# A change to a kernel

A Trainium2 kernel in raw Bass. Each change is traced through the code before it is run; then its result is given, and at the end why.

## The inputs

From the reference program:

~~~python
kernel_name = 'mk_gnn_resnorm_d4_gnn_r32_5cd20b'
~~~

The reference program's inputs, by name, type and shape:

~~~text
x: float32 [3125, 64]
src: int32 [103125]
dst: int32 [103125]
edge_attr_3: float32 [103125, 3]
edge_attr_32: float32 [103125, 32]
L0_gnn_W1: float32 [64, 64]
L0_gnn_a_src1: float32 [4, 16]
L0_gnn_a_dst1: float32 [4, 16]
L0_gnn_b1: float32 [64]
L0_gnn_W2: float32 [64, 64]
L0_gnn_a_src2: float32 [1, 64]
L0_gnn_a_dst2: float32 [1, 64]
L0_gnn_b2: float32 [64]
L1_gnn_q1_w: float32 [64, 64]
L1_gnn_q1_b: float32 [64]
L1_gnn_k1_w: float32 [64, 64]
L1_gnn_k1_b: float32 [64]
L1_gnn_v1_w: float32 [64, 64]
L1_gnn_v1_b: float32 [64]
L1_gnn_e1_w: float32 [32, 64]
L1_gnn_s1_w: float32 [64, 64]
L1_gnn_s1_b: float32 [64]
L1_gnn_q2_w: float32 [64, 64]
L1_gnn_q2_b: float32 [64]
L1_gnn_k2_w: float32 [64, 64]
L1_gnn_k2_b: float32 [64]
L1_gnn_v2_w: float32 [64, 64]
L1_gnn_v2_b: float32 [64]
L1_gnn_e2_w: float32 [32, 64]
L1_gnn_s2_w: float32 [64, 64]
L1_gnn_s2_b: float32 [64]
L1_gnn_skip_w: float32 [128, 64]
L1_gnn_skip_b: float32 [64]
L2_gnn_Wd1: float32 [3, 64]
L2_gnn_bd1: float32 [64]
L2_gnn_g1: float32 [64]
L2_gnn_b1: float32 [64]
L2_gnn_Wd2: float32 [64, 64]
L2_gnn_bd2: float32 [64]
L2_gnn_g2: float32 [64]
L2_gnn_b2: float32 [64]
L2_gnn_W1: float32 [64, 64]
L2_gnn_W2: float32 [64, 64]
L2_gnn_W3: float32 [64, 64]
~~~

## The kernel

This version passes the check below. Parts that the changes do not touch are left out, as marked.

~~~python
import numpy as np
import concourse.bass as bass
from concourse import mybir
from contextlib import ExitStack
N, E, D = 3125, 103125, 64
NP, NT = 125, 25
T = 128
J = 4
W = J * T
G = 102
U = 3
B = 6
assert B % U == 0 and G % B == 0
S = G * W
EP = 2 * S
TILES = EP // T
BIG = 1.0e30
OOB = 1.0e6
EPS = 1e-5
DE = 32
MLP_IN = ["gat1", "gat2"]
KINDS = ["gat1", "gat2", "tc1", "tc2", "pt", "gc1", "gc2"]
CI, CB, CM, CN = 0, 128, 256, 320
CE, CO = CN + NT, CN + NT + 128
CW = CO + 128
def shape_constants():
    c = np.zeros((128, CW), np.float32)
    c[:, CI:CI + 128] = np.eye(128)
    c[:64, CB:CB + 64] = 1
    c[64:, CB + 64:CB + 128] = 1
    for k in range(2):
        c[k::2, CE + 128 * k:CE + 128 * k + 128] = np.eye(128)[k::2]
    f = np.arange(64)
    c[:64, CM:CM + 64] = f[:, None] // 16 == f[None, :] // 16
    c[:NP, CN:CN + NT] = np.arange(N).reshape(NP, NT)
    return c
def build(nc, a):
    f32, bf16, i32 = mybir.dt.float32, mybir.dt.bfloat16, mybir.dt.int32
    ALU, ACT, AX = mybir.AluOpType, mybir.ActivationFunctionType, mybir.AxisListType.X
# ... lines 40 to 42 left out
    def sb(name, shape, dt=f32):
        return ctx.enter_context(nc.sbuf_tensor(name, shape, dt))
    def dram(name, shape, dt=f32):
        return nc.dram_tensor(name, shape, dt, kind="Internal").ap()
    sems = {}
    def sem(name):
        if name not in sems:
            sems[name] = ctx.enter_context(nc.semaphore(name))
        return sems[name]
    def need(eng, name, value):
        if not isinstance(value, int) or value > 0:
            eng.wait_ge(sem(name), value)
    with ctx:
# ... lines 56 to 68 left out
        X = sb("X", [NP, NT, D])
        H = sb("H", [NP, NT, D])
        scratch = [sb(f"scratch{i}", [128, NT, D]) for i in range(3)]
        tmp, SK = [t[0:NP] for t in scratch[0:2]], scratch[2][0:NP]
        TT = sb("TT", [128, NT, 256])
        R = sb("R", [NP, NT, 128])
# ... lines 75 to 110 left out
        M = [sb(f"M{i}", [128, W + 1]) for i in range(U)]
# ... lines 112 to 116 left out
        O = [sb(f"O{i}", [128, 2, J, 128]) for i in range(U)]
        O3 = [o[:, :, :, 0:64] for o in O]
        mg = sb("mg", [128, 3])
        mgb = sb("mgb", [64, 3])
        mw = sb("mw", [64, 6])
        parity = sb("parity", [64, 2])
        ps = [ctx.enter_context(nc.psum_tensor(f"ps{i}", [128, 512], f32)) for i in range(8)]
        pX, pS, pV, pR, pN, pD = ps[0], ps[1], ps[2:5], ps[5], ps[6], ps[7]
        flat = lambda t: t.rearrange("p t c -> p (t c)")
        bc = lambda t: t.unsqueeze(2).to_broadcast([NP, NT, 64])
        class Chain:
            def __init__(self, name):
                self.eng, self.sem, self.n = None, sem(name), 0
            def __call__(self, instruction):
                self.n += 1
                instruction.then_inc(self.sem, 1)
                self.eng.wait_ge(self.sem, self.n)
        node_chain = Chain("vector_chain")
        def dve_chain(dve):
            node_chain.eng = dve
            return node_chain
        MG = G // 2
        LAG = 7
        K = 2 * J
        BATCHES = G // U + 1
        LATE = [m for m in range(G, 2 * (MG - 1) + LAG + 1) if m % 2]
        assert MG % U == 0 and len(LATE) == U and LAG >= 2 * U + 1
        mu = mspread = pR
        mv = pV[2][:, 0:U * K]
        rootT = pV[2][0:U * K, 128:256]
        parts = lambda t: [t[:, :, :].rearrange("p t c -> p (t c)")[:, W * j:W * j + W] for j in range(3)]
        ring = parts(scratch[0]) + parts(scratch[1])
        first = parts(scratch[2])
        second = [t[:, :] for t in ea]
        early = h1T[0:64, :, :].rearrange("p t c -> p (t c)")
        mx = [early[0:7, W * j:W * j + W] for j in range(U)]
        picks = early[0:U * K, U * W:U * W + 64 * U * K]
        msq = sb("msq", [128, W])
        root = sb("root", [128, U * K])
        roots = sb("roots", [U * K, 128])
        def mlp_here(it, m):
            return not isinstance(it, int) or m in LATE or (0 <= m < G and not (m % 2 and m < LAG))
        def mlp_before(kind, it, m):
            m = m // 2 if m < LAG else G - U + LATE.index(m) if m in LATE else m - U
            return G * order(kind) + B * it + m
        def mlp_done(kind, it, m):
            return mlp_before(kind, it, m) + 1
        def mlp_group(it, m):
            return (m - LAG * (m % 2)) // 2
        def mlp_lap(kind, it, b):
            return MG // U * order(kind) + it + b // U
        def batch_before(kind, it, i):
            return BATCHES * order(kind) + B // U * it + i
        def batch_layers(it, i):
            return LATE if i == BATCHES - 1 else [m for m in range(U * i, U * i + U) if mlp_here(it, m)]
        def batch_columns(m):
            return (BATCHES - 1, K * LATE.index(m)) if m in LATE else (m // U, K * (m % U))
        def mlp_load(sp, kind, it, c):
            b = c // 2
            q = b % U
            if b >= U or order(kind) > 0:
                sp.wait_ge(sem("mlp_products"), mlp_done(kind, it, c - 2 * U))
            g = MG * order(kind) + B // 2 * it + b
            sp.dma_start(mx[q][0:6, :], a["ea3"][ds(g, 1), :, :].rearrange("a p j -> p (a j)")) \
                .then_inc(sem(f"mlp_in{q}"), 16)
        def mlp_product(pe, kind, it, m):
            b = mlp_group(it, m)
            if m % 2:
                pe.wait_ge(sem("mlp_gelus"), mlp_done(kind, it, m - LAG))
                w, x = wd2[:, :], first[b % U]
            else:
                pe.wait_ge(sem(f"mlp_in{b % U}"), 16 * (mlp_lap(kind, it, b) + 1))
                w, x = wd1[:, :], mx[b % U]
            need(pe, "mlp_kept", mlp_before(kind, it, m))
            pe.matmul(mu[:, :], w, x, start=True, stop=True).then_inc(sem("mlp_products"), 1)
        def mlp_keep(act, kind, it, m):
            act.wait_ge(sem("mlp_products"), mlp_done(kind, it, m))
            u = ring[m % (2 * U)]
            act.activation(u, mu[:, :], ACT.Identity, bias=pv4[:, 2 if m % 2 else 5:3 if m % 2 else 6]) \
                .then_inc(sem("mlp_kept"), 1)
            act.wait_ge(sem("mlp_kept"), mlp_done(kind, it, m))
            need(act, "mlp_variances", mlp_before(kind, it, m))
            act.activation(msq[:, :], u, ACT.Square).then_inc(sem("mlp_squared"), 1)
        def mlp_variance(pe, kind, it, m):
            i, column = batch_columns(m)
            pe.wait_ge(sem("mlp_squared"), mlp_done(kind, it, m))
            need(pe, "mlp_logged", batch_before(kind, it, i))
            need(pe, "mlp_roots_kept", batch_before(kind, it, i) - (m < G and m % U == 0))
            for j in range(J):
                last = pe.matmul(mv[:, column + 2 * j:column + 2 * j + 2], msq[:, T * j:T * j + T],
                                 bones[:, 0:128:64], start=True, stop=True)
            last.then_inc(sem("mlp_variances"), 1)
        def batch_roots(act, kind, it, i):
            n = batch_before(kind, it, i)
            act.wait_ge(sem("mlp_variances"), mlp_done(kind, it, batch_layers(it, i)[-1]))
            need(act, "mlp_roots_turned", n)
            act.activation(root[:, :], mv, ACT.Ln, bias=epsc[:, :], scale=1.0 / D).then_inc(sem("mlp_logged"), 1)
            act.wait_ge(sem("mlp_logged"), n + 1)
            act.activation(root[:, :], root[:, :], ACT.Exp, scale=-0.5).then_inc(sem("mlp_rooted"), 1)
        def batch_turn(pe, kind, it, i):
            n = batch_before(kind, it, i)
            pe.wait_ge(sem("mlp_rooted"), n + 1)
            need(pe, "mlp_roots_kept", n)
            pe.transpose(rootT, root[:, :], ident).then_inc(sem("mlp_roots_turned"), 1)
        def batch_keep(dve, kind, it, i):
            dve.wait_ge(sem("mlp_roots_turned"), batch_before(kind, it, i) + 1)
            need(dve, "mlp_spread", mlp_before(kind, it, batch_layers(it, i)[0]))
            dve.tensor_copy(roots[:, :], rootT).then_inc(sem("mlp_roots_kept"), 1)
        def mlp_spread(pe, kind, it, m, product):
            i, row = batch_columns(m)
            pe.wait_ge(sem("mlp_roots_kept"), batch_before(kind, it, i) + 1)
            pe.wait_ge(sem("mlp_kept"), mlp_done(kind, it, product))
            need(pe, "mlp_scaled", mlp_before(kind, it, m))
            for j in range(J):
                r = row + 2 * j
                last = pe.matmul(mspread[:, T * j:T * j + T], picks[:, 64 * r:64 * r + 128], roots[:, :],
                                 start=True, stop=True)
            last.then_inc(sem("mlp_spread"), 1)
        def mlp_scale(dve, kind, it, m):
            u = ring[m % (2 * U)]
            dve.wait_ge(sem("mlp_spread"), mlp_done(kind, it, m))
            dve.tensor_tensor(u, u, mspread[:, :], ALU.mult).then_inc(sem("mlp_scaled"), 1)
        def mlp_gelus(act, kind, it, i):
            layers = batch_layers(it, i)
            for m in layers:
                b, k = mlp_group(it, m), m % 2
                act.wait_ge(sem("mlp_scaled"), mlp_done(kind, it, m))
                if k and (b >= U or order(kind) > 0):
                    act.wait_ge(sem(f"mlp_stored{b % U}"), 16 * mlp_lap(kind, it, b))
                act.activation((second if k else first)[b % U], ring[m % (2 * U)], ACT.Gelu,
                               scale=pv4[:, 3 * k:3 * k + 1], bias=pv4[:, 1 + 3 * k:2 + 3 * k]) \
                    .then_inc(sem("mlp_gelus"), 1)
            for m in layers:
                if m % 2:
                    b = mlp_group(it, m)
                    act.wait_ge(sem("mlp_gelus"), mlp_done(kind, it, m))
                    act.dma_start(dist[ds(MG * order(kind) + B // 2 * it + b, 1), :, :]
                                  .rearrange("a p j -> p (a j)"), second[b % U]) \
                        .then_inc(sem(f"mlp_stored{b % U}"), 16)
        def mlp_due(it, m):
            m = m - U - 1
            return m if mlp_here(it, m) else None
        def mlp_step_pe(pe, kind, it, c, place):
            if place == 1 and c > 0 and mlp_here(it, c - 1):
                mlp_variance(pe, kind, it, c - 1)
            if place == 1 and c % U == 1 and c > U:
                batch_turn(pe, kind, it, c // U - 1)
            if place == (c % U == 1) and mlp_due(it, c) is not None:
                mlp_spread(pe, kind, it, mlp_due(it, c), last_layer(it, c - 1))
            if place == 1 and mlp_here(it, c):
                if mlp_due(it, c) is not None:
                    pe.wait_ge(sem("mlp_scaled"), mlp_done(kind, it, mlp_due(it, c)))
                mlp_product(pe, kind, it, c)
        def last_layer(it, m):
            while not mlp_here(it, m):
                m -= 1
            return m
        def mlp_step_act(act, kind, it, c):
            if c % U == 0 and c > U:
                mlp_gelus(act, kind, it, c // U - 2)
            if c % U == 0 and c > 0:
                batch_roots(act, kind, it, c // U - 1)
            if mlp_here(it, c):
                mlp_keep(act, kind, it, c)
        def mlp_step_dve(dve, kind, it, c, place):
            if c % U == 1 and c > U and place == 1:
                batch_keep(dve, kind, it, c // U - 1)
            if place == (c % U == 1) and mlp_due(it, c) is not None:
                mlp_scale(dve, kind, it, mlp_due(it, c))
        def mlp_tail_pe(pe, kind):
            full = G // U - 1
            mlp_variance(pe, kind, 0, G - 1)
            mlp_spread(pe, kind, 0, G - U - 1, G - 1)
            batch_turn(pe, kind, 0, full)
            for m in batch_layers(0, full):
                mlp_spread(pe, kind, 0, m, G - 1)
            pe.wait_ge(sem("mlp_scaled"), mlp_done(kind, 0, G - 1))
            for m in LATE:
                mlp_product(pe, kind, 0, m)
                mlp_variance(pe, kind, 0, m)
            batch_turn(pe, kind, 0, full + 1)
            for m in LATE:
                mlp_spread(pe, kind, 0, m, LATE[-1])
        def mlp_tail_act(act, kind):
            full = G // U - 1
            batch_roots(act, kind, 0, full)
            mlp_gelus(act, kind, 0, full - 1)
            mlp_gelus(act, kind, 0, full)
            for m in LATE:
                mlp_keep(act, kind, 0, m)
            batch_roots(act, kind, 0, full + 1)
            mlp_gelus(act, kind, 0, full + 1)
        def mlp_tail_dve(dve, kind):
            full = G // U - 1
            mlp_scale(dve, kind, 0, G - U - 1)
            for i in (full, full + 1):
                batch_keep(dve, kind, 0, i)
                for m in batch_layers(0, i):
                    mlp_scale(dve, kind, 0, m)
            for q in range(U):
                dve.wait_ge(sem(f"mlp_stored{q}"), 16 * (MG // U) * (order(kind) + 1))
        def order(kind):
            return KINDS.index(kind)
        def base(kind):
            return G * (int(kind[-1]) - 1) if kind.startswith("gc") else G * order(kind)
        def count(kind, it, c):
            return base(kind) + B * it + c + 1
        def lap(it, c):
            return B // U * it + c // U
        def head(kind):
            return 2 * B if kind in MLP_IN else B
        def rows_merged(kind):
            return sum(1 if k.startswith("gc") else 2 for k in KINDS[:order(kind) + 1])
        def nload(kind):
            return 2 if kind.startswith("gc") else 4 if kind.startswith("gat") else 5
        def loads_before(kind):
            return 16 * (G // U) * sum(nload(k) for k in KINDS[:order(kind)])
        def uses(kind, it, c):
            return (G // U) * order(kind) + lap(it, c)
        def walk(eng, step, head=B):
            for c in range(head):
                step(0, c, c == 0, False)
            with eng.Fori(0, (G - B - head) // B) as it:
                for c in range(head, head + B):
                    step(it, c, False, False)
            for c in range(G - B, G):
                step(0, c, False, c == G - 1)
        def pass_sp(sp, kind):
            gc = kind.startswith("gc")
            if not gc:
                sp.wait_ge(sem(f"{kind}_spread"), 16 * 2 * NT)
            def step(it, c, first, last):
                s = c % U
                g = B * it + c
                n = count(kind, it, c)
                if kind in MLP_IN and c % 2 == 0:
                    mlp_load(sp, kind, it, c)
                need(sp, f"{kind}_gathered{s}", 2 * J * 16 * lap(it, c))
                sp.dma_start(ix[s][:, :], a["src_g"][ds(g, 1), :, :].rearrange("a p j -> p (a j)")) \
                    .then_inc(sem(f"indices{s}"), 16)
                loaded = sem(f"loaded{s}")
                if gc:
                    need(sp, "gc_summed", n - U)
                    for h in range(2):
                        sp.dma_start(fl[s][64 * h:64 * h + 64, 0:W],
                                     flags[ds(g, 1), h, 0:W].to_broadcast([64, W])).then_inc(loaded, 16)
                    return
                need(sp, "shifted", n - U)
                need(sp, "values_turned", n - U)
                for h in range(2):
                    sp.dma_start(fl[s][64 * h:64 * h + 64, :], flags[ds(g, 1), h, :].to_broadcast([64, 2 * W])) \
                        .then_inc(loaded, 16)
                sv = spread.rearrange("(c g j p) f -> c g p j f", c=2, g=G, j=J)
                for h in range(2):
                    sp.dma_start(xd[s][:, :, h, :], sv[h, ds(g, 1)].rearrange("a p j f -> p (a j) f")) \
                        .then_inc(loaded, 16)
                if kind in ("tc1", "tc2"):
                    sp.dma_start(ea[s][0:64, :], a["ea32"][ds(g, 1), :, :].rearrange("a p j -> p (a j)")) \
                        .then_inc(loaded, 16)
                if kind == "pt":
                    sp.dma_start(ea[s][:, :], dist[ds(g, 1), :, :].rearrange("a p j -> p (a j)")) \
                        .then_inc(loaded, 16)
            walk(sp, step, head(kind))
        def pass_pool(pool, kind):
            gc = kind.startswith("gc")
            pool.wait_ge(sem("tables_written"), 16 * (order(kind) + 1))
            def step(it, c, first, last):
                s = c % U
                pool.wait_ge(sem(f"indices{s}"), 16 * (uses(kind, it, c) + 1))
                need(pool, "gc_turned" if gc else "values_turned", count(kind, it, c) - U)
                if not isinstance(it, int):
                    pool.nop(nofuse=True)
                for h in range(2):
                    for j in range(J):
                        k = h * J + j
                        src = table3 if gc else table
                        to = Gt[s][:, j, 0, 64 * h:64 * h + 64] if gc else Gt[s][:, j, h, :]
                        pool.indirect_dma_start(out=to, out_offset=None, in_=src[:, :],
                                                in_offset=on_axis0(ix[s][:, k:k + 1])) \
                            .then_inc(sem(f"{kind}_gathered{s}"), 16)
            walk(pool, step, head(kind))
        def pass_pe(pe, kind):
            gat = kind.startswith("gat")
            edge = None if gat else ident if kind == "pt" else we[int(kind == "tc2")]
            ek = 128 if kind == "pt" else 64
            VS = 2 if gat else U
            def turn(out, s, half, signal):
                if edge is not None:
                    pe.matmul(out[:, :], edge[0:ek, :], ea[s][0:ek, :], start=True, stop=False)
                for j in range(J):
                    rows = Gt[s][:, j, :, :].rearrange("p c f -> p (c f)")[:, half:256:2]
                    cols = out[:, T * j:T * j + T]
                    if edge is None:
                        last = pe.transpose(cols, rows, ident)
                    else:
                        last = pe.matmul(cols, rows, ident, start=False, stop=(j == J - 1))
                last.then_inc(sem(signal), 1)
            def turn_targets(it, c):
                s = c % U
                n = count(kind, it, c)
                pe.wait_ge(sem(f"loaded{s}"), loads_before(kind) + 16 * nload(kind) * (lap(it, c) + 1))
                need(pe, "spread_out", n - 1)
                for j in range(J):
                    last = pe.transpose(pX[:, T * j:T * j + T],
                                        xd[s][:, j, :, :].rearrange("p c f -> p (c f)"), ident)
                last.then_inc(sem("targets_turned"), 1)
            def turn_sources(it, c):
                s = c % U
                n = count(kind, it, c)
                pe.wait_ge(sem(f"{kind}_gathered{s}"), 2 * J * 16 * (lap(it, c) + 1))
                need(pe, "combined", n - 1)
                turn(pS, s, 0, "logits_turned")
                need(pe, "weighed", n - VS)
                turn(pV[c % VS], s, 1, "values_turned")
            def score(it, c):
                s = c % U
                n = count(kind, it, c)
                pe.wait_ge(sem("combined"), n)
                need(pe, "arguments", n - 1)
                pe.matmul(pR[:, :], bones8[:, :], sr[:, :], start=True, stop=True).then_inc(sem("scored"), 1)
            def turn_back(it, c):
                s = c % U
                n = count(kind, it, c)
                pe.wait_ge(sem("denominated"), n)
                need(pe, "evacuated", n - 1)
                for j in range(J):
                    out, part = pD[:, T * j:T * j + T], den[s][:, T * j:T * j + T]
                    if gat:
                        pe.matmul(out, part, even, start=True, stop=False)
                        pe.matmul(out, M[s][:, T * j + 1:T * j + T + 1], odd, start=False, stop=True)
                    else:
                        pe.transpose(out, part, ident)
                pe.wait_ge(sem("numerated"), n)
                for j in range(J):
                    last = pe.transpose(pN[:, T * j:T * j + T], num[s][:, T * j:T * j + T], ident)
                last.then_inc(sem("turned_back"), 1)
            def step(it, c, first, last):
                s = c % U
                if not last:
                    turn_targets(it, c + 1)
                if kind in ("tc1", "tc2"):
                    score(it, c)
                if gat:
                    mlp_step_pe(pe, kind, it, c, 0)
                if not last:
                    turn_sources(it, c + 1)
                if not first:
                    turn_back(it, c - 1)
                if gat:
                    mlp_step_pe(pe, kind, it, c, 1)
            turn_targets(0, 0)
            turn_sources(0, 0)
            walk(pe, step, head(kind))
            turn_back(0, G - 1)
            if gat:
                mlp_tail_pe(pe, kind)
        def sum_pe(pe, kind):
            def turn_back(it, c):
                s = c % U
                n = count(kind, it, c)
                pe.wait_ge(sem("gc_summed"), n)
                need(pe, "gc_evacuated", n - 1)
                for j in range(J):
                    last = pe.transpose(pN[:, T * j:T * j + T], num[s][:, T * j:T * j + T], ident)
                last.then_inc(sem("gc_back"), 1)
            def step(it, c, first, last):
                s = c % U
                n = count(kind, it, c)
                pe.wait_ge(sem(f"{kind}_gathered{s}"), 2 * J * 16 * (lap(it, c) + 1))
                need(pe, "gc_summed", n - U)
                for j in range(J):
                    turned = pe.transpose(pV[s][:, T * j:T * j + T], Gt[s][:, j, 0, :], ident)
                turned.then_inc(sem("gc_turned"), 1)
                if not first:
                    turn_back(it, c - 1)
            walk(pe, step)
            turn_back(0, G - 1)
        def merge_states(dve, kind, gc):
            chain = dve_chain(dve)
            if gc:
                dve.wait_ge(sem("gc_summed"), base(kind) + G)
                chain(dve.tensor_copy(mg[:, 1:2], num[U - 1][:, W - 1:W]))
            else:
                dve.wait_ge(sem("numerated"), base(kind) + G)
                dve.wait_ge(sem("denominated"), base(kind) + G)
                chain(dve.tensor_copy(mg[:, 0:1], M[U - 1][:, W:W + 1]))
                chain(dve.tensor_copy(mg[:, 1:2], num[U - 1][:, W - 1:W]))
                chain(dve.tensor_copy(mg[:, 2:3], den[U - 1][:, W - 1:W]))
            dve.sem_inc(sem("last"), 1)
            dve.wait_ge(sem("moved"), 16 * (order(kind) + 1))
            if gc:
                chain(dve.scalar_tensor_tensor(mw[:, 4:5], mgb[:, 1:2], cross[:, 0:1], mg[0:64, 1:2],
                                               ALU.mult, ALU.add))
            else:
                chain(dve.tensor_tensor(mw[:, 0:1], mgb[:, 0:1], crossb[:, :], ALU.add))
                chain(dve.tensor_tensor(mw[:, 1:2], mw[:, 0:1], mg[0:64, 0:1], ALU.max))
                chain(dve.tensor_tensor(mw[:, 2:3], mg[0:64, 0:1], mw[:, 1:2], ALU.subtract))
                chain(dve.tensor_tensor(mw[:, 3:4], mw[:, 0:1], mw[:, 1:2], ALU.subtract))
                dve.sem_inc(sem("merge_arg"), 1)
                dve.wait_ge(sem("merge_exp"), order(kind) + 1)
                chain(dve.tensor_tensor(mgb[:, 1:2], mgb[:, 1:2], mw[:, 3:4], ALU.mult))
                chain(dve.tensor_tensor(mgb[:, 2:3], mgb[:, 2:3], mw[:, 3:4], ALU.mult))
                chain(dve.scalar_tensor_tensor(mw[:, 4:5], mg[0:64, 1:2], mw[:, 2:3], mgb[:, 1:2],
                                               ALU.mult, ALU.add))
                chain(dve.scalar_tensor_tensor(mw[:, 5:6], mg[0:64, 2:3], mw[:, 2:3], mgb[:, 2:3],
                                               ALU.mult, ALU.add))
                if kind.startswith("gat"):
                    chain(dve.tensor_tensor(mw[:, 5:6], mw[:, 5:6], parity[:, 0:1], ALU.mult))
                    chain(dve.scalar_tensor_tensor(mw[:, 5:6], mw[:, 1:2], parity[:, 1:2], mw[:, 5:6],
                                                   ALU.mult, ALU.add))
            dve.sem_inc(sem("merged"), 1)
        def sum_dve(dve, kind):
            def step(it, c, first, last):
                s = c % U
                n = count(kind, it, c)
                dve.wait_ge(sem(f"loaded{s}"), loads_before(kind) + 16 * nload(kind) * (lap(it, c) + 1))
                dve.wait_ge(sem("gc_turned"), n)
                need(dve, "gc_back", n - U)
                need(dve, "gc_summed", n - 1)
                dve.tensor_tensor_scan(num[s][:, :], fl[s][:, 0:W], pV[s][:, :], num[s - 1][:, W - 1:W],
                                       ALU.mult, ALU.add).then_inc(sem("gc_summed"), 1)
            walk(dve, step)
            merge_states(dve, kind, True)
        def pass_dve(dve, kind):
            tc, gat = kind in ("tc1", "tc2"), kind.startswith("gat")
            tc_base = base(kind) - base("tc1")
            logit = pR if tc else sl if gat else sr
            def spread_targets(it, c):
                s = c % U
                n = count(kind, it, c)
                dve.wait_ge(sem("targets_turned"), n)
                dve.wait_ge(sem(f"loaded{s}"), loads_before(kind) + 16 * nload(kind) * (lap(it, c) + 1))
                dve.tensor_tensor_scan(ex[s][:, :], fl[s][:, 0:W], pX[:, :], ex[s - 1][:, W - 1:W],
                                       ALU.mult, ALU.add).then_inc(sem("spread_out"), 1)
            def step(it, c, first, last):
                s = c % U
                n = count(kind, it, c)
                new = fl[s][:, W:2 * W]
                dve.wait_ge(sem("spread_out"), n)
                dve.wait_ge(sem("logits_turned"), n)
                dve.tensor_tensor(sr[:, :], pS[:, :], ex[s][:, :], ALU.mult if tc else ALU.add) \
                    .then_inc(sem("combined"), 1)
                if not last:
                    spread_targets(it, c + 1)
                if gat:
                    dve.wait_ge(sem("combined"), n)
                    dve.scalar_tensor_tensor(sl[:, :], sr[:, :], 0.2, sr[:, :], ALU.mult, ALU.max) \
                        .then_inc(sem("logits"), 1)
                if not first:
                    weigh(it, c - 1)
                if gat:
                    need(dve, "turned_back", n - U)
                dve.tensor_copy(M[s][:, 0:1], M[s - 1][:, W:W + 1]).then_inc(sem("max_carried"), 1)
                if tc:
                    dve.wait_ge(sem("scored"), n - base("tc1"))
                elif gat:
                    dve.wait_ge(sem("logits"), n)
                else:
                    dve.wait_ge(sem("combined"), n)
                dve.tensor_tensor_scan(M[s][:, 1:W + 1], new, logit[:, :], M[s - 1][:, W:W + 1],
                                       ALU.add, ALU.max).then_inc(sem("maxima"), 1)
                if not first:
                    sum_denominators(it, c - 1)
                dve.wait_ge(sem("max_carried"), n)
                dve.wait_ge(sem("maxima"), n)
                need(dve, "exponentiated", n - 1)
                dve.tensor_tensor(arg[:, W:2 * W], logit[:, :], M[s][:, 1:W + 1], ALU.subtract) \
                    .then_inc(sem("arguments"), 1)
                dve.tensor_tensor(arg[:, 0:W], M[s][:, 0:W], new, ALU.add).then_inc(sem("shifted"), 1)
                if gat:
                    mlp_step_dve(dve, kind, it, c, 0)
                if not first:
                    sum_numerators(it, c - 1)
                dve.wait_ge(sem("shifted"), n)
                dve.tensor_tensor(arg[:, 0:W], arg[:, 0:W], M[s][:, 1:W + 1], ALU.subtract) \
                    .then_inc(sem("decays"), 1)
                if gat:
                    mlp_step_dve(dve, kind, it, c, 1)
            def weigh(it, c):
                s = c % U
                n = count(kind, it, c)
                dve.wait_ge(sem("exponentiated"), n)
                dve.wait_ge(sem("values_turned"), n)
                need(dve, "numerated", n - 1)
                values = pV[c % (2 if gat else U)]
                dve.tensor_tensor(pv[:, :], ap[:, W:2 * W], values[:, :], ALU.mult) \
                    .then_inc(sem("weighed"), 1)
            def sum_denominators(it, c):
                s = c % U
                n = count(kind, it, c)
                need(dve, "turned_back", n - U)
                need(dve, "denominated", n - 1)
                dve.tensor_tensor_scan(den[s][:, :], ap[:, 0:W], ap[:, W:2 * W], den[s - 1][:, W - 1:W],
                                       ALU.mult, ALU.add).then_inc(sem("denominated"), 1)
            def sum_numerators(it, c):
                s = c % U
                dve.wait_ge(sem("weighed"), count(kind, it, c))
                dve.tensor_tensor_scan(num[s][:, :], ap[:, 0:W], pv[:, :], num[s - 1][:, W - 1:W],
                                       ALU.mult, ALU.add).then_inc(sem("numerated"), 1)
            spread_targets(0, 0)
            walk(dve, step, head(kind))
            for part in (weigh, sum_denominators, sum_numerators):
                part(0, G - 1)
            merge_states(dve, kind, False)
            if gat:
                mlp_tail_dve(dve, kind)
        def pass_act(act, kind):
            gc, gat = kind.startswith("gc"), kind.startswith("gat")
            w = 64 if gc else 128
            to = (ends3 if gc else ends).rearrange("(c g j p) f -> c g p j f", c=2, g=G, j=J)
            def exponentiate(it, c):
                s = c % U
                n = count(kind, it, c)
                act.wait_ge(sem("arguments"), n)
                act.wait_ge(sem("decays"), n)
                need(act, "denominated", n - 1)
                need(act, "numerated", n - 1)
                act.activation(ap[:, :], arg[:, :], ACT.Exp).then_inc(sem("exponentiated"), 1)
            def evacuate(it, c):
                s = c % U
                n = count(kind, it, c)
                act.wait_ge(sem("gc_back" if gc else "turned_back"), n)
                need(act, f"stored{s}", 32 * uses(kind, it, c))
                o = sem("gc_evacuated" if gc else "evacuated")
                for k, bank in enumerate([pN] if gc else [pN, pD]):
                    kept = act.activation(O[s][:, :, :, 64 * k:64 * k + 64],
                                          bank[:, :].rearrange("p (j c f) -> p c j f", j=J, c=2), ACT.Copy)
                kept.then_inc(o, 1)
                act.wait_ge(o, n)
                for h in range(2):
                    act.dma_start(to[h, ds(B * it + c, 1)].rearrange("a p j f -> p (a j) f"), O[s][:, h, :, 0:w]) \
                        .then_inc(sem(f"stored{s}"), 16)
            def step(it, c, first, last):
                s = c % U
                if gc:
                    evacuate(it, c)
                    return
                exponentiate(it, c)
                if not first:
                    evacuate(it, c - 1)
                if gat:
                    mlp_step_act(act, kind, it, c)
            walk(act, step, head(kind))
            if not gc:
                evacuate(0, G - 1)
                act.wait_ge(sem("merge_arg"), order(kind) + 1)
                act.activation(mw[:, 2:4], mw[:, 2:4], ACT.Exp).then_inc(sem("merge_exp"), 1)
            if gat:
                mlp_tail_act(act, kind)
        def merge_sp(sp, kind):
            gc = kind.startswith("gc")
            sp.wait_ge(sem("last"), order(kind) + 1)
            sp.dma_start(mgb[:, :], mg[64:128, :]).then_inc(sem("moved"), 16)
            sp.wait_ge(sem("merged"), order(kind) + 1)
            for s in range(U):
                sp.wait_ge(sem(f"stored{s}"), 32 * (G // U) * (order(kind) + 1))
            if gc:
                sp.dma_start(ends3[S - 1, :].rearrange("(f a) -> f a", a=1), mw[:, 4:5]) \
                    .then_inc(sem("row_merged"), 16)
            else:
                for h in range(2):
                    sp.dma_start(ends[S - 1, 64 * h:64 * h + 64].rearrange("(f a) -> f a", a=1),
                                 mw[:, 4 + h:5 + h]).then_inc(sem("row_merged"), 16)
        def take_pool(pool, kind):
            gc = kind.startswith("gc")
            pool.wait_ge(sem("row_merged"), 16 * rows_merged(kind))
            for t in range(NT):
                pool.indirect_dma_start(out=R3[:, t, :] if gc else R[:, t, :], out_offset=None,
                                        in_=(ends3 if gc else ends)[:, :],
                                        in_offset=on_axis0(idx_end[:, t:t + 1])) \
                    .then_inc(sem("taken"), 16)
        def scatter_pool(pool, kind):
            pool.wait_ge(sem("tabled"), NT * (order(kind) + 1))
            for t in range(NT):
                for ix_ in (idx_a, idx_b):
                    pool.indirect_dma_start(out=spread[:, :], out_offset=on_axis0(ix_[:, t:t + 1]),
                                            in_=TT[0:NP, t, 128:192], in_offset=None,
                                            bounds_check=EP - 1, oob_is_err=False) \
                        .then_inc(sem(f"{kind}_spread"), 16)
        def tables_sp(sp, kind):
            sp.wait_ge(sem("tabled"), NT * (order(kind) + 1))
            sp.dma_start(table.rearrange("(p t) c -> p t c", t=NT), TT[0:NP, :, 0:128]) \
                .then_inc(sem("tables_written"), 16)
        SOFT = KINDS[:5]
        NORMS = ["gat2", "tc2", "pt", "gc2"]
        CH = [(i, min(4, NT - i)) for i in range(0, NT, 4)]
        def turns_before(kind, tag):
            done = [(k, g) for k in SOFT for g in (("x", "h2") if k == "tc2" else ("x",))]
            return len(CH) * done.index((kind, tag))
        def turn_nodes_pe(pe, kind, x, tag):
            b = turns_before(kind, tag)
            for k, (t0, m) in enumerate(CH):
                if k >= 2:
                    pe.wait_ge(sem("nodes_kept"), b + k - 1)
                for i in range(m):
                    last = pe.transpose(ps[7 * (k % 2)][0:64, NP * i:NP * i + NP], x[:, t0 + i, :], ident[0:NP, 0:NP])
                last.then_inc(sem("nodes_turned"), 1)
        def turn_nodes_act(act, kind, to, tag):
            b = turns_before(kind, tag)
            for k, (t0, m) in enumerate(CH):
                act.wait_ge(sem("nodes_turned"), b + k + 1)
                act.activation(to[0:64, t0:t0 + m, :],
                               ps[7 * (k % 2)][0:64, 0:NP * m].rearrange("p (t n) -> p t n", n=NP), ACT.Copy) \
                    .then_inc(sem("nodes_kept"), 1)
        def tables_pe(pe, kind, x, to):
            pe.wait_ge(sem(f"{kind}_features"), 1)
            turn_nodes_pe(pe, kind, x, "x")
            pe.wait_ge(sem("nodes_kept"), turns_before(kind, "x") + len(CH))
            w = wc[kind]
            for t in range(NT):
                if t >= 2:
                    pe.wait_ge(sem("tabled"), NT * order(kind) + t - 1)
                pe.matmul(ps[5 + t % 2][0:NP, 0:w.shape[1]], to[:, t, :], w[:, :], start=True, stop=True) \
                    .then_inc(sem("multiplied"), 1)
        def tables_dve(dve, kind):
            w = wc[kind].shape[1]
            for t in range(NT):
                dve.wait_ge(sem("multiplied"), NT * order(kind) + t + 1)
                out = ps[5 + t % 2][0:NP, :]
                dve.tensor_copy(TT[0:NP, t, 0:128].rearrange("p (f h) -> p h f", h=2),
                                out[:, 0:128].rearrange("p (h f) -> p h f", h=2))
                dve.tensor_copy(TT[0:NP, t, 128:w], out[:, 128:w]).then_inc(sem("tabled"), 1)
        def layer_norm(c, dve, kind, x):
            c(dve.tensor_reduce(st1[0][:, :], x[:, :, :], AX, ALU.add))
            c(dve.tensor_scalar(st1[0][:, :], st1[0][:, :], -1.0 / D, None, ALU.mult))
            c(dve.tensor_tensor(x[:, :, :], x[:, :, :], bc(st1[0][:, :]), ALU.add))
            c(dve.tensor_tensor(tmp[0][:, :, :], x[:, :, :], x[:, :, :], ALU.mult))
            c(dve.tensor_reduce(st1[0][:, :], tmp[0][:, :, :], AX, ALU.add))
            c(dve.tensor_scalar(st1[0][:, :], st1[0][:, :], 1.0 / D, EPS, ALU.mult, ALU.add))
            dve.sem_inc(sem("variances"), 1)
            dve.wait_ge(sem("deviations"), NORMS.index(kind) + 1)
            c(dve.reciprocal(st1[1][:, :], st1[1][:, :]))
            c(dve.tensor_tensor(x[:, :, :], x[:, :, :], bc(st1[1][:, :]), ALU.mult))
        def sqrt_act(act, kind, tag):
            if tag == "std":
                act.wait_ge(sem("variances"), NORMS.index(kind) + 1)
            else:
                act.wait_ge(sem("squared_norms"), 1)
            act.activation(st1[1][:, :], st1[0][:, :], ACT.Sqrt) \
                .then_inc(sem("deviations" if tag == "std" else "norms"), 1)
        def divide(c, dve, kind, out):
            dve.wait_ge(sem("taken"), 16 * NT * (order(kind) + 1))
            c(dve.reciprocal(out[:, :, :], R[:, :, 64:128]))
            c(dve.tensor_tensor(out[:, :, :], out[:, :, :], R[:, :, 0:64], ALU.mult))
            c(dve.tensor_tensor(out[:, :, :], out[:, :, :], bc(has[:, :]), ALU.mult))
# ... lines 762 to 847 left out
        def post_act(act, kind):
            if kind.startswith("gat"):
                act.wait_ge(sem("loop_args"), order(kind) + 1)
                for t in (tmp[0], SK):
# ... lines 852 to 861 left out
        def post_pe(pe, kind):
            if kind != "tc2":
                return
            pe.wait_ge(sem("h2_ready"), 1)
            turn_nodes_pe(pe, kind, H, "h2")
            pe.wait_ge(sem("nodes_kept"), turns_before(kind, "h2") + len(CH))
            for t in range(NT):
                if t >= 2:
                    pe.wait_ge(sem("skip_added"), t - 1)
                out = ps[5 + t % 2][0:NP, 0:64]
                pe.matmul(out, h1T[0:64, t, :], skw[0:64, 0, :], start=True, stop=False)
                pe.matmul(out, xT[:, t, :], skw[:, 1, :], start=False, stop=True).then_inc(sem("skipped"), 1)
        node_in = {"gat1": (X, xT), "gat2": (H, xT), "tc1": (X, xT), "tc2": (H, h1T), "pt": (X, xT)}
        DI = TT[:, :, :].rearrange("p t c -> p (t c)").bitcast(i32)
# ... lines 876 to 878 left out
        ZC = 3072
# ... lines 880 to 884 left out
            def load(dst, src, name="setup_loaded"):
                n[0] += 16
                sp.dma_start(dst, src).then_inc(sem(name), 16)
# ... lines 888 to 937 left out
        LOADS = 5 + 1 + 1 + 2 + 1 + 4 + 2 * (8 + 2 + 1) + 3 + 3 + 2 * (1 + 1 + 1 + 4 + 1)
        bd2row = sb("bd2row", [1, 128])
        ecol = sb("ecol", [1, 1])
        def setup_pool(pool):
            pool.wait_ge(sem("tile_index"), 1)
            for t in range(NT):
                pool.indirect_dma_start(out=rows_i[:, t, :], out_offset=None, in_=a["dst_rows"][:, :],
                                        in_offset=on_axis0(idx_t[:, t:t + 1])).then_inc(sem("rows_in"), 16)
        def setup_pe(pe):
            pe.wait_ge(sem("amat_made"), 1)
            for k in range(2):
                pe.matmul(ps[6][0:64, 192 * k:192 * k + 192], wT[:, k, :], amat[:, k, :], start=True, stop=True) \
                    .then_inc(sem("gat_weights"), 1)
            pe.matmul(ps[7][:, 0:1], bd2row[:, :], cst[0:1, CI:CI + 1], start=True, stop=True) \
                .then_inc(sem("bd2_turned"), 1)
        def setup_dve(dve):
# ... lines 954 to 990 left out
            for k in range(2):
                dve.wait_ge(sem("gat_weights"), 2)
                c(dve.tensor_copy(wc[f"gat{k + 1}"][0:64, :], ps[6][0:64, 192 * k:192 * k + 192]))
            dve.wait_ge(sem("bd2_turned"), 1)
            c(dve.tensor_copy(pv4[:, 2:3], ps[7][:, 0:1]))
# ... lines 996 to 1032 left out
            c(dve.tensor_copy(idx_end[:, :], t1[:, :]))
            def place(out, value, keep):
                c(dve.tensor_tensor(keep, keep, has[:, :], ALU.mult))
                c(dve.tensor_scalar(value, value, -OOB, None, ALU.add))
                c(dve.tensor_tensor(value, value, keep, ALU.mult))
                c(dve.tensor_scalar(value, value, OOB, None, ALU.add))
                c(dve.tensor_copy(out[:, :], value))
            c(dve.tensor_copy(t1[:, :], starts[:, :]))
            c(dve.tensor_scalar(t2[:, :], starts[:, :], float(S), None, ALU.is_lt))
            place(idx_a, t1[:, :], t2[:, :])
            c(dve.tensor_scalar(t1[:, :], endsn[:, :], -1.0, float(3 * S), ALU.mult, ALU.add))
            c(dve.tensor_scalar(t2[:, :], endsn[:, :], float(S), None, ALU.is_gt))
            place(idx_b, t1[:, :], t2[:, :])
            dve.sem_inc(sem("gat1_features"), 2)
        def setup_act(act):
            act.wait_ge(sem("degrees"), 1)
            act.activation(dinv[:, :], st1[0][:, :], ACT.Sqrt).then_inc(sem("degree_root"), 1)
# ... lines 1050 to 1069 left out
        def _(pool):
            setup_pool(pool)
            pool.wait_ge(sem("gat1_features"), 2)
            pool.wait_ge(sem("spread_zero"), 16 * (EP * 64 // 128 // (2 * W)))
            for kind in KINDS:
                if kind in SOFT:
                    scatter_pool(pool, kind)
                pass_pool(pool, kind)
                take_pool(pool, kind)
        @block.tensor
        def _(pe):
            setup_pe(pe)
            for kind in KINDS:
                if kind in SOFT:
                    tables_pe(pe, kind, *node_in[kind])
                (pass_pe if kind in SOFT else sum_pe)(pe, kind)
                post_pe(pe, kind)
        @block.vector
        def _(dve):
            setup_dve(dve)
            for kind in KINDS:
                if kind in SOFT:
                    tables_dve(dve, kind)
                (pass_dve if kind in SOFT else sum_dve)(dve, kind)
                post_dve(dve, kind)
        @block.scalar
        def _(act):
            setup_act(act)
            for kind in KINDS:
                if kind in SOFT:
                    turn_nodes_act(act, kind, node_in[kind][1], "x")
                pass_act(act, kind)
                post_act(act, kind)
WEIGHTS = (["L0_gnn_" + w for w in ("a_src1", "a_dst1", "b1", "a_src2", "a_dst2", "b2")]
# ... lines 1104 to 1106 left out
def lay_out(inputs):
    f = {k: np.asarray(v) for k, v in inputs.items()}
    def streams(v, pad):
        v = np.concatenate([v, np.full((EP - E,) + v.shape[1:], pad, v.dtype)])
        return np.stack([v[:S], v[S:][::-1]])
    src = streams(f["src"], 0).reshape(2, G, J, T)
    dst = np.concatenate([f["dst"], np.full(EP - E, N, f["dst"].dtype)])
    both = streams(f["dst"], N)
    arrays = {
        "x": f["x"],
        "consts": shape_constants(),
        "src_g": np.ascontiguousarray(src.transpose(1, 3, 0, 2).reshape(G, T, 2 * J)),
        "dst_s": np.ascontiguousarray(np.concatenate([np.full((2, 1), -1, both.dtype), both], 1)),
        "dst_rows": dst.reshape(TILES, T),
        "heads": np.ascontiguousarray(dst[::T]),
# ... lines 1122 to 1131 left out
def kernel(**inputs):
# ... lines 1133 to 1137 left out
    for name, v in arrays.items():
        feeds[f"in_{name}"] = v
        a[name] = nc.dram_tensor(f"in_{name}", v.shape, mybir.dt.from_np(v.dtype), kind="ExternalInput").ap()
    a["out"] = nc.dram_tensor("out_0", (N, D), mybir.dt.float32, kind="ExternalOutput").ap()
# ... lines 1142 to 1145 left out
~~~

## The check

Each version is built for the chip and then run in the instruction-level simulator with its race detector on. The run must end, and the outputs must be finite and agree with the reference within bounds. A version can fail by a data race, a semaphore race, a deadlock, NaN or inf, wrong values, a read of memory that it has not written, or a refusal by the build. The simulator fills memory that was never written with NaN and refuses most reads of bytes that still belong to an earlier tile.

## Change 1, to the kernel above

~~~diff
--- before.py
+++ after.py
@@ -155,7 +155,7 @@
         root = sb("root", [128, U * K])
         roots = sb("roots", [U * K, 128])
         def mlp_here(it, m):
-            return not isinstance(it, int) or m in LATE or (0 <= m < G and not (m % 2 and m < LAG))
+            return m >= 0 and (not isinstance(it, int) or m in LATE or (m < G and not (m % 2 and m < LAG)))
         def mlp_before(kind, it, m):
             m = m // 2 if m < LAG else G - U + LATE.index(m) if m in LATE else m - U
             return G * order(kind) + B * it + m
@@ -206,12 +206,13 @@
                 last = pe.matmul(mv[:, column + 2 * j:column + 2 * j + 2], msq[:, T * j:T * j + T],
                                  bones[:, 0:128:64], start=True, stop=True)
             last.then_inc(sem("mlp_variances"), 1)
-        def batch_roots(act, kind, it, i):
+        def batch_logs(act, kind, it, i):
             n = batch_before(kind, it, i)
             act.wait_ge(sem("mlp_variances"), mlp_done(kind, it, batch_layers(it, i)[-1]))
             need(act, "mlp_roots_turned", n)
             act.activation(root[:, :], mv, ACT.Ln, bias=epsc[:, :], scale=1.0 / D).then_inc(sem("mlp_logged"), 1)
-            act.wait_ge(sem("mlp_logged"), n + 1)
+        def batch_roots(act, kind, it, i):
+            act.wait_ge(sem("mlp_logged"), batch_before(kind, it, i) + 1)
             act.activation(root[:, :], root[:, :], ACT.Exp, scale=-0.5).then_inc(sem("mlp_rooted"), 1)
         def batch_turn(pe, kind, it, i):
             n = batch_before(kind, it, i)
@@ -253,36 +254,38 @@
                     act.dma_start(dist[ds(MG * order(kind) + B // 2 * it + b, 1), :, :]
                                   .rearrange("a p j -> p (a j)"), second[b % U]) \
                         .then_inc(sem(f"mlp_stored{b % U}"), 16)
-        def mlp_due(it, m):
-            m = m - U - 1
+        def spread_at(it, c, place):
+            m = c - 5 if c % U == 2 and place == 0 else c - 4 if c % U == 2 or (c % U == 0 and place == 0) else -1
             return m if mlp_here(it, m) else None
-        def mlp_step_pe(pe, kind, it, c, place):
-            if place == 1 and c > 0 and mlp_here(it, c - 1):
-                mlp_variance(pe, kind, it, c - 1)
-            if place == 1 and c % U == 1 and c > U:
-                batch_turn(pe, kind, it, c // U - 1)
-            if place == (c % U == 1) and mlp_due(it, c) is not None:
-                mlp_spread(pe, kind, it, mlp_due(it, c), last_layer(it, c - 1))
-            if place == 1 and mlp_here(it, c):
-                if mlp_due(it, c) is not None:
-                    pe.wait_ge(sem("mlp_scaled"), mlp_done(kind, it, mlp_due(it, c)))
-                mlp_product(pe, kind, it, c)
         def last_layer(it, m):
             while not mlp_here(it, m):
                 m -= 1
             return m
-        def mlp_step_act(act, kind, it, c):
-            if c % U == 0 and c > U:
+        def mlp_step_pe(pe, kind, it, c, place):
+            if place == 1 and c > 0 and mlp_here(it, c - 1):
+                mlp_variance(pe, kind, it, c - 1)
+            if spread_at(it, c, place) is not None:
+                mlp_spread(pe, kind, it, spread_at(it, c, place), last_layer(it, c - 1))
+            if place == 1 and mlp_here(it, c):
+                if c >= LAG:
+                    m = last_layer(it, c - 5 if c % U == 1 else c - 4)
+                    pe.wait_ge(sem("mlp_scaled"), mlp_done(kind, it, m))
+                mlp_product(pe, kind, it, c)
+        def mlp_step_act(act, kind, it, c, place):
+            if c % U == 0 and c > U and place == 0:
                 mlp_gelus(act, kind, it, c // U - 2)
-            if c % U == 0 and c > 0:
+            if c % U == 0 and c > 0 and place == 1:
+                batch_logs(act, kind, it, c // U - 1)
+            if mlp_here(it, c) and place == 1:
+                mlp_keep(act, kind, it, c)
+            if c % U == 0 and c > 0 and place == 1:
                 batch_roots(act, kind, it, c // U - 1)
-            if mlp_here(it, c):
-                mlp_keep(act, kind, it, c)
         def mlp_step_dve(dve, kind, it, c, place):
-            if c % U == 1 and c > U and place == 1:
+            if c % U == 2 and c > U and place == 0:
                 batch_keep(dve, kind, it, c // U - 1)
-            if place == (c % U == 1) and mlp_due(it, c) is not None:
-                mlp_scale(dve, kind, it, mlp_due(it, c))
+            m = c - 5 if (c % U, place) in ((0, 0), (2, 1)) else c - 4 if (c % U, place) == (0, 1) else -1
+            if mlp_here(it, m):
+                mlp_scale(dve, kind, it, m)
         def mlp_tail_pe(pe, kind):
             full = G // U - 1
             mlp_variance(pe, kind, 0, G - 1)
@@ -299,16 +302,19 @@
                 mlp_spread(pe, kind, 0, m, LATE[-1])
         def mlp_tail_act(act, kind):
             full = G // U - 1
+            batch_logs(act, kind, 0, full)
             batch_roots(act, kind, 0, full)
             mlp_gelus(act, kind, 0, full - 1)
             mlp_gelus(act, kind, 0, full)
             for m in LATE:
                 mlp_keep(act, kind, 0, m)
+            batch_logs(act, kind, 0, full + 1)
             batch_roots(act, kind, 0, full + 1)
             mlp_gelus(act, kind, 0, full + 1)
         def mlp_tail_dve(dve, kind):
             full = G // U - 1
-            mlp_scale(dve, kind, 0, G - U - 1)
+            for m in (G - U - 2, G - U - 1):
+                mlp_scale(dve, kind, 0, m)
             for i in (full, full + 1):
                 batch_keep(dve, kind, 0, i)
                 for m in batch_layers(0, i):
@@ -452,20 +458,23 @@
                 last.then_inc(sem("turned_back"), 1)
             def step(it, c, first, last):
                 s = c % U
-                if not last:
-                    turn_targets(it, c + 1)
                 if kind in ("tc1", "tc2"):
                     score(it, c)
+                if gat and c % U == 2 and c > U:
+                    batch_turn(pe, kind, it, c // U - 1)
+                if not last:
+                    turn_sources(it, c + 1)
+                if c + 2 < G:
+                    turn_targets(it, c + 2)
                 if gat:
                     mlp_step_pe(pe, kind, it, c, 0)
-                if not last:
-                    turn_sources(it, c + 1)
                 if not first:
                     turn_back(it, c - 1)
                 if gat:
                     mlp_step_pe(pe, kind, it, c, 1)
             turn_targets(0, 0)
             turn_sources(0, 0)
+            turn_targets(0, 1)
             walk(pe, step, head(kind))
             turn_back(0, G - 1)
             if gat:
@@ -565,6 +574,8 @@
                 if not first:
                     weigh(it, c - 1)
                 if gat:
+                    mlp_step_dve(dve, kind, it, c, 0)
+                if gat:
                     need(dve, "turned_back", n - U)
                 dve.tensor_copy(M[s][:, 0:1], M[s - 1][:, W:W + 1]).then_inc(sem("max_carried"), 1)
                 if tc:
@@ -584,14 +595,12 @@
                     .then_inc(sem("arguments"), 1)
                 dve.tensor_tensor(arg[:, 0:W], M[s][:, 0:W], new, ALU.add).then_inc(sem("shifted"), 1)
                 if gat:
-                    mlp_step_dve(dve, kind, it, c, 0)
+                    mlp_step_dve(dve, kind, it, c, 1)
                 if not first:
                     sum_numerators(it, c - 1)
                 dve.wait_ge(sem("shifted"), n)
                 dve.tensor_tensor(arg[:, 0:W], arg[:, 0:W], M[s][:, 1:W + 1], ALU.subtract) \
                     .then_inc(sem("decays"), 1)
-                if gat:
-                    mlp_step_dve(dve, kind, it, c, 1)
             def weigh(it, c):
                 s = c % U
                 n = count(kind, it, c)
@@ -652,10 +661,12 @@
                     evacuate(it, c)
                     return
                 exponentiate(it, c)
+                if gat:
+                    mlp_step_act(act, kind, it, c, 0)
                 if not first:
                     evacuate(it, c - 1)
                 if gat:
-                    mlp_step_act(act, kind, it, c)
+                    mlp_step_act(act, kind, it, c, 1)
             walk(act, step, head(kind))
             if not gc:
                 evacuate(0, G - 1)
~~~

### Trace

1. Diff, hunk by hunk.
 - `mlp_here` gains `m >= 0`.
 - `batch_roots` is split: `batch_logs` does Ln from `mv` into `root` and increments `mlp_logged`; `batch_roots` waits on it, does Exp and increments `mlp_rooted`.
 - `mlp_due` becomes `spread_at`. `mlp_step_pe` takes a new schedule for spreads into `mspread` (= `pR`, also `mu`) and a new `mlp_scaled` wait before the product. `mlp_step_act` gains two places.
 - `mlp_step_dve` moves `batch_keep` to c%3==2, place 0, and the scales to (2,1), (0,0), (0,1).
 - `mlp_tail_act` gains `batch_logs`. `mlp_tail_dve` scales G-U-2 = 97 and G-U-1 = 98.
 - The PE step moves `batch_turn` and `turn_sources(c+1)` to the front and runs `turn_targets` two tiles ahead (`pX`, `xd`, `loaded{s}`).
 - In the DVE step, place 0 goes before the carry copy and place 1 before `sum_numerators`.
 - In the ACT step, place 0 precedes `evacuate`.

2. Targets two ahead: can `pX` be overwritten early? `turn_targets(c+2)` waits `need(pe, "spread_out", n - 1)`, the scan of tile c+1, which DVE issues in step c after `combined(c)`. PE has already passed `logits_turned(c)` in step c-1, so that scan is reachable. The load of c+2 into slot (c+2)%3 waits `shifted` and `values_turned` of c-1, both from step c-1 or earlier. The last call is c=99 for tile 101, by `if c + 2 < G`; tiles 0 and 1 are turned before the walk. This closes, for the tc and pt passes too.

3. Sources earlier: `turn_sources(c+1)` waits `combined(c)` and, for gat, `weighed(c-1)`. The latter is in DVE step c, before place 0, and needs `exponentiated(c-1)`, which needs `decays(c-1)` from DVE step c-1. The scales in step c-1 depend only on PE spreads of steps up to c-1. No cycle in the middle of the walk from this.

4. First trips of the MLP. Present layers are 0, 2, 4, 6, 7, 8 and so on. At c=2 and c=3 `spread_at` gives negative m, which `m >= 0` rejects. At c=3 ACT logs batch 0 after variance(2) on PE. At c=5 PE turns batch 0, then spreads m=0 at place 0; place 1 gives m=1, absent. At c=6 place 0, m=2 is spread.
 Question: product 6 skips the scaled wait, since 6 < `LAG`; can it overwrite `pR` under scale(2)? DVE issues scale(2) at (6, place 1), before `sum_numerators(5)`. PE's `turn_back(5)` sits between and waits `numerated` for tile 5. The Trainium skill's PSUM page gives VectorE's queue as strict FIFO, and the scan follows scale(2) on that queue with its increment on completion. Whether a strict detector takes that later increment as completion of scale(2) is the only residue. The code elsewhere uses the same form: in `tables_dve` only the second of two copies increments `tabled`, and PE then rewrites the bank both read. No failure is established here.

5. PSUM bank `pV[2]` with `mv` and `rootT`. For batch k-1: variance(3k) at PE step 3k+1 needs `mlp_logged` ≥ k and `mlp_roots_kept` ≥ k-1. `batch_turn(k-1)` comes at step 3k+2. Variance(3k+1) at place 1 of 3k+2 needs `mlp_roots_kept` ≥ k, met by `batch_keep` at DVE step 3k+2 place 0. Ln of batch k waits for the batch's last variance. Reads and writes of the bank are separated by semaphores.

6. `root`: Ln waits `mlp_roots_turned` ≥ n; Exp waits `mlp_logged` ≥ n+1. The new `mlp_keep` between them writes the ring and `msq` only. This closes.

7. Middle trip, c=3k+2: PE spreads 3k-3 at place 0 and 3k-2 at place 1 (after `mlp_scaled` covers 3k-3, done by DVE at (3k+2, place 1)). Then product 3k+2 waits scaled of c-4 = 3k-2. DVE scales 3k-2 at (0,0), that is, in step 3k+3. So PE in step c now waits on DVE in step c+1.
 Mid-walk, DVE reaches that point: `combined(3k+3)` needs sources turned at the front of PE step 3k+2; `spread_targets(3k+4)` needs targets turned in the same step; `weigh(3k+2)` needs `exponentiated(3k+2)`, which ACT does at the start of its step 3k+2, before `mlp_keep(3k+2)`. So the forward wait is met while a next step exists.

8. Last trip: c = G-1 = 101, and 101 % 3 = 2. Does a step 102 exist? No; `walk` ends at `range(G - B, G)`.
 PE step 101 spreads 96 at place 0 and 97 at place 1, then runs
 `m = last_layer(it, c - 5 if c % U == 1 else c - 4)` with result 97, and `pe.wait_ge(sem("mlp_scaled"), mlp_done(kind, it, m))`. For gat1 that is 97 - 3 + 1 = 95.
 By the end of DVE's walk the scaled layers are 0, 2, 4, 6 and 7 to 96, which is 4 + 90 = 94. The 95th is layer 97, now issued only by `for m in (G - U - 2, G - U - 1)` in `mlp_tail_dve`.

9. Can DVE reach that tail first? After the walk `pass_dve` runs weigh, denominators and numerators of tile 101, then `merge_states(dve, kind, False)`, then `mlp_tail_dve`. The three parts can finish: `exponentiated(101)` and `values_turned(101)` come earlier than the blocked place, and the denominators need only `turned_back(98)`.
 `merge_states` then executes `dve.wait_ge(sem("merge_exp"), order(kind) + 1)`. That increment is in `pass_act`, after `walk(act, step, head(kind))` and after `evacuate(0, G - 1)`.

10. Can ACT leave its walk? At c=101, place 1, `mlp_here(0, 101)` is true (101 < 102 and 101 ≥ `LAG`), so `mlp_keep(act, kind, 0, 101)` waits `mlp_products` for layer 101. That product is the one PE holds behind `mlp_scaled` ≥ 95. `evacuate(0, 101)` also needs `turned_back(101)`, which PE issues after its walk.
 The cycle is PE product 101 → DVE scale 97 in the tail → `merge_exp` → ACT keep 101 → PE product 101. Nothing else increments these semaphores: `mlp_scaled` only in `mlp_scale`, `merge_exp` only after ACT's walk.
 In the earlier version `mlp_due` at c=101 gave 97 and DVE scaled it inside step 101, so its tail held only 98.

11. Remaining places. The Fori body starts at c=12, so m=7 is the lowest new scaled layer there and layer counts stay linear in `it`. The ring slot m%6 is reused after gelus of batch k-2 at c=3k, ahead of `mlp_keep(3k)` on ACT. Setup, `post_*` and the SP block are partly left out; none can supply the missing increments, because `merge_exp` sits in printed `pass_act` order.

12. Weighing: the residue in step 4 is closed by the order through `numerated`. The cycle in steps 8 to 10 is met on every schedule, in the first gat pass, at its last tile. The forecast is that the engines wait on each other for ever near the end of gat1.

Verdict before the run: it deadlocks (chance of passing: 3 in 100).

### Result

The version deadlocked.

~~~text
DeadlockException: Deadlock detected!
simulate(): machine quiescent with 12 timeline(s) still parked — deadlock:
  Core 0: DVE waits for ACT, ACT waits for PE, PE waits for DVE.
  The program has branches, so an instruction said to be still to come may never run.
  Core 0: DVE is stuck at I-14238 (TensorTensor, kernel.py:526): merge_exp (Sem213) is 0 and must be >= 1. ACT I-18196 (Activation, kernel.py:674) would add 1, but comes 8 instructions after I-18184, where ACT is stuck; 4 more instructions would add to it.
  Core 0: ACT is stuck at I-18184 (Activation, kernel.py:195): mlp_products (Sem126) is 98 and must be >= 99. PE I-8891 (Matmult, kernel.py:191) would add 1, but comes 1 instruction after I-8890, where PE is stuck; 27 more instructions would add to it.
  Core 0: PE is stuck at I-8890 (EventSemaphore, just before kernel.py:191): mlp_scaled (Sem192) is 9
~~~

## Trying a fix

Steps 8 to 10 found this: mlp_products 98 of 99 is product 101 missing for ACT, merge_exp 0 of 1 holds DVE, and PE's mlp_scaled value is cut after "9". Layer 97 must be scaled before `merge_states`; layer 98 may stay in the tail.

~~~diff
--- before.py
+++ after.py
@@ -314,6 +314,5 @@
         def mlp_tail_dve(dve, kind):
             full = G // U - 1
-            for m in (G - U - 2, G - U - 1):
-                mlp_scale(dve, kind, 0, m)
+            mlp_scale(dve, kind, 0, G - U - 1)
             for i in (full, full + 1):
                 batch_keep(dve, kind, 0, i)
@@ -625,4 +624,6 @@
             spread_targets(0, 0)
             walk(dve, step, head(kind))
+            if gat:
+                mlp_scale(dve, kind, 0, G - U - 2)
             for part in (weigh, sum_denominators, sum_numerators):
                 part(0, G - 1)
~~~

After its walk DVE waits only for spread 97, which needs `mlp_scaled` at 94 and `turn_back(100)`, both supplied inside DVE step 101. The increment to 95 frees product 101, then ACT's keep and `merge_exp`. Scale order and counts stay 97, then 98. The remaining risk is a hidden race, chiefly product 6 against scale 2, ordered only through `numerated`, or a fault in the later passes that the deadlock kept from running. Chance of passing: 83 in 100.

The patched version passed the check.

The pass confirms that all passes finish once layer 97 is scaled right after DVE's walk; the patched version was not run on a chip. It cures the fault and keeps the schedule. Scaling layer 97 inside DVE step 101 would also do, but only after `sum_numerators(it, c - 1)`: PE issues spread 97 after `turn_back(100)`, which waits for that scan. `turn_back(100)` is PE's call: DVE step 101 supplies its `numerated` and `denominated`.

## Why change 1 failed

A wait can be met only if each increment that it needs comes, on the engine that issues it, before every wait that depends on the waiter getting past this one. Before the change, `mlp_due` gave 97 at c = 101, so DVE scaled that layer inside its walk, ahead of `merge_states`. The rule rests on the code's own waits; the Trainium skill's page on debugging hangs names unsatisfiable semaphore waits as a usual cause, so a chip would hang too (not run).

The trace in hindsight. The forecast was right, and the deciding steps 8 to 10 hold. Step 10's closing words "its tail held only 98" are loose: after 98 the earlier tail also scaled the batch layers 99 to 101 and 103, 105 and 107, which changes nothing in the cycle. On step 4's question about product 6 following scale(2), the patched version keeps those lines and met no race report, which says nothing further about a chip. No deciding step rested on left-out lines.

To carry over. When a software pipeline moves a consumer into the following step while its producer waits for it in the current one, run the last trip: the leftover consumer must come before any wait in the epilogue that depends on the stalled engine.
